# A change to a kernel

A Trainium2 kernel in raw Bass. Each change is traced through the code before it is run; then its result is given, and at the end why.

## The inputs

The reference program's inputs, by name, type and shape:

~~~text
x: float32 [4, 512, 128]
cond_1024: float32 [4, 128]
ctx_1024: float32 [4, 77, 128]
L0_xcond_attn1_wq: float32 [128, 1024]
L0_xcond_attn1_wk: float32 [128, 1024]
L0_xcond_attn1_wv: float32 [128, 1024]
L0_xcond_attn1_wo: float32 [1024, 128]
L0_xcond_attn1_bo: float32 [128]
L0_xcond_attn2_wq: float32 [128, 1024]
L0_xcond_attn2_wk: float32 [128, 1024]
L0_xcond_attn2_wv: float32 [128, 1024]
L0_xcond_attn2_wo: float32 [1024, 128]
L0_xcond_attn2_bo: float32 [128]
L0_xcond_ff_w1: float32 [128, 1024]
L0_xcond_ff_b1: float32 [1024]
L0_xcond_ff_w2: float32 [512, 128]
L0_xcond_ff_b2: float32 [128]
L0_xcond_norm1_w: float32 [128, 256]
L0_xcond_norm1_b: float32 [256]
L0_xcond_norm2_w: float32 [128, 256]
L0_xcond_norm2_b: float32 [256]
L0_xcond_norm3_w: float32 [128, 256]
L0_xcond_norm3_b: float32 [256]
L0_ffn_ln_g: float32 [128]
L0_ffn_ln_b: float32 [128]
L0_ffn_Wq: float32 [128, 1024]
L0_ffn_Wk: float32 [128, 1024]
L0_ffn_Wv: float32 [128, 1024]
L0_ffn_q_scale: float32 [16, 1, 64]
L0_ffn_k_scale: float32 [16, 1, 64]
L0_ffn_Wo: float32 [1024, 128]
L0_ffn_gate_w: float32 [128, 8]
L0_ffn_gate_b: float32 [8]
L0_ffn_w1: float32 [8, 128, 512]
L0_ffn_b1: float32 [8, 512]
L0_ffn_w2: float32 [8, 512, 128]
L0_ffn_b2: float32 [8, 128]
L1_xcond_W: float32 [128, 128]
L1_xcond_kernel: float32 [256, 384]
L1_xcond_recurrent_kernel: float32 [128, 384]
L1_xcond_bias: float32 [384]
L1_ffn_gate_w: float32 [8, 128]
L1_ffn_w1: float32 [8, 128, 512]
L1_ffn_w2: float32 [8, 512, 128]
~~~

## The kernel

This version passes the check below. Parts that the changes do not touch are left out, as marked.

~~~python
import math
from contextlib import ExitStack
import concourse.bass as bass
from concourse import mybir
F32 = mybir.dt.float32
BF16 = mybir.dt.bfloat16
U32 = mybir.dt.uint32
ALU = mybir.AluOpType
ACT = mybir.ActivationFunctionType
AX = mybir.AxisListType
P = 128
B = 4
S = 512
NT = S // P
CTX = 77
CPAD = 96
NP = 8
HD = 64
E = 8
FC = 4
TOPK = 2 * S // E
EPS, EPS_L2 = 1e-5, 1e-12
# ... lines 23 to 29 stand in the diff
LATE = {"masks": 2 * P, "ones_half": P, "cond_t": B, "norm_w": 6 * P, "norm_b": 6, "ctx_t": B * CPAD, "ctx_k": 3 * P,
        "bo1_rows": P, "bo2_rows": P, "ffb2_rows": P, "ln_cols": 2, "g_rows": P, "b_rows": P, "qk_gain": 2 * NP,
        "gate_w": E, "gate_b_rows": E, "gw2": E, "w_t": P, "k_ctx": 3 * P, "r_w": 4 * P, "x_w": 3 * P,
        "bias_rows": 3 * P, "is_key": 3, "numbers": TOPK}
class Counted:
    def __init__(self, sem):
        self.sem, self.base = sem, 0
def layer_norm(nc, ln, name, src, eps_sb, ident, rows_out=None, cols_out=None, scale=None, shift=None,
               add_to=None, gain_rows=None, bias_rows=None, per=NT, at=0, ahead=None):
    n_tiles = B * per
    with ExitStack() as ctx:
        def sb(n, shape):
            return ctx.enter_context(nc.sbuf_tensor(f"{name}_{n}", shape, F32))
        stats, mv = sb("stats", [P, n_tiles, 6]), sb("mv", [P, n_tiles, 2])
        std, rstd = sb("std", [P, n_tiles]), sb("rstd", [P, n_tiles])
        xn = rows_out if gain_rows is None and rows_out is not None else sb("xn", [P, n_tiles, P])
        tp = [ctx.enter_context(nc.psum_tensor(f"{name}_tp{b}", [P, S], F32)) for b in range(B)] if cols_out else None
        block = ctx.enter_context(nc.Block())
        def wait(eng, what, n):
            eng.wait_ge(ln[what].sem, n + ln[what].base)
        if ahead is not None:
            @block.sync
            def _(sp):
                ahead(sp)
        @block.vector
        def _(dve):
# ... lines 56 to 63 left out
            dve.reciprocal(rstd[:], std[:]).then_inc(ln["rstd"].sem, 1)
# ... lines 65 to 78 left out
        def _(act):
            wait(act, "aggr", 1)
            act.activation(std[:], mv[:, :, 1], ACT.Sqrt, bias=eps_sb).then_inc(ln["sqrt"].sem, 1)
            if cols_out is not None:
                for b in range(B):
                    wait(act, "turned", b + 1)
                    act.activation(cols_out(b), tp[b][:, 0:per * P], ACT.Identity, bias=shift(b), scale=scale(b))
# ... lines 86 to 105 left out
def attention(nc, spent, name, h_cols, y, wqkv, wo, weights, ident, out_bias=None, masks=None, norm=None, q_scale=1.0, on_pool=None, then=None):
    causal = masks is not None
    U = 2 * NT
# ... lines 109 to 116 left out
    with ExitStack() as ctx:
        def sb(n, shape, dt=F32):
            return ctx.enter_context(nc.sbuf_tensor(f"{name}_{n}", shape, dt))
        def pb(n):
            return ctx.enter_context(nc.psum_tensor(f"{name}_{n}", [P, S], F32))
        def sem(n):
            return cleared(nc, spent, f"{name}_{n}")
# ... lines 124 to 127 left out
        negmax, total, rtotal = sb("negmax", [P, U]), sb("total", [P, U]), sb("rtotal", [P, U])
        sc = [pb(f"sc{i}") for i in range(4)]
        pt = [pb(f"pt{i}") for i in range(2)]
        ot, vb = pb("ot"), pb("vb")
        s_pq, s_pk, s_pv = sem("pq"), sem("pk"), sem("pv")
        s_qe, s_ke, s_ve = sem("qe"), sem("ke"), sem("ve")
        s_sc, s_max, s_exp, s_rt, s_pn = sem("sc"), sem("max"), sem("exp"), sem("rt"), sem("pn")
# ... lines 135 to 165 left out
        def _(pe):
            def project_qk(it, pair, b):
                wait_positive(pe, s_w, pair * 16 + 16)
                wait_positive(pe, s_exp, it * U - 2)
# ... lines 170 to 177 left out
            def square_sums(it):
                wait_positive(pe, s_exp, it * U)
# ... lines 180 to 192 left out
            def scores(it, n):
                for j in range(2):
# ... lines 195 to 198 left out
                    else:
                        wait_positive(pe, s_exp, it * U + u - 3)
# ... lines 201 to 263 left out
            def turn_rows(b):
                pe.wait_ge(s_nrows, b + 1)
                pe.wait_ge(s_exp, NP * B * U)
# ... lines 267 to 275 left out
        def _(act):
# ... lines 277 to 287 left out
            def norms(it):
                for i in range(2):
                    wait_positive(act, s_ss, it * 2 + i + 1)
                    wait_positive(act, (s_qe, s_ke)[i], it)
                    act.activation(rnorm[:, i, :], sc[2 + i][:], ACT.Ln, bias=eps_l2[i],
# ... lines 293 to 295 left out
            def exponentials(it, u):
                wait_positive(act, s_max, it * U + u + 1)
                act.activation(probs[:, u % 4, 0:keys(u // 2)], sc[u % 4][:, 0:keys(u // 2)], ACT.Exp,
                               bias=negmax[:, u:u + 1], accum_out=total[:, u:u + 1]).then_inc(s_exp, 1)
# ... lines 300 to 342 left out
            for b in range(B):
                act.wait_ge(s_nturn, b + 1)
                act.activation(cols_out(b), sc[b][:], ACT.Identity, bias=shift(b), scale=scale(b))
        @block.vector
        def _(dve):
            def maximum(it, u):
                wait_positive(dve, s_sc, it * U + u + 1)
                dve.tensor_reduce(negmax[:, u:u + 1], sc[u % 4][:, 0:keys(u // 2)], axis=AX.X, op=ALU.max,
                                  negate=True).then_inc(s_max, 1)
            def normalise(it, u):
                wait_positive(dve, s_exp, it * U + u + 1)
                dve.reciprocal(rtotal[:, u:u + 1], total[:, u:u + 1]).then_inc(s_rt, 1)
                wait_positive(dve, s_rt, it * U + u + 1)
                row = probs[:, u % 4, 0:keys(u // 2)]
                dve.tensor_scalar(row, row, rtotal[:, u:u + 1], None, ALU.mult).then_inc(s_pn, 1)
# ... lines 358 to 416 left out
            else:
                dve.tensor_tensor(y[:], y[:], out_bias.rearrange("p (a d) -> p a d", a=1).broadcast_to([P, B * NT, P]),
# ... lines 419 to 427 left out
def first_causal(nc, spent, name, h_cols, y, wqkv, wo, weights, ident, masks, norm, q_scale, kc, vc):
# ... lines 429 to 433 left out
    with ExitStack() as ctx:
        def sb(n, shape, dt=F32):
            return ctx.enter_context(nc.sbuf_tensor(f"{name}_{n}", shape, dt))
        def pb(n):
            return ctx.enter_context(nc.psum_tensor(f"{name}_{n}", [P, S], F32))
        def sem(n):
            return cleared(nc, spent, f"{name}_{n}")
# ... lines 441 to 444 left out
        negmax, total, rtotal = sb("negmax", [P, 2 * B]), sb("total", [P, 2 * B]), sb("rtotal", [P, 2 * B])
        qk, sc = [pb(f"qk{i}") for i in range(2)], [pb(f"sc{j}") for j in range(2)]
        ss, vb, pt, ot = pb("ss"), pb("vb"), pb("pt"), pb("ot")
# ... lines 448 to 451 left out
        s_sc, s_max, s_exp, s_rt, s_pn, s_pt, s_pte = (sem(n) for n in ("sc", "max", "exp", "rt", "pn", "pt", "pte"))
# ... lines 453 to 464 left out
        def _(pe):
# ... lines 466 to 483 left out
            def scores(it, j):
                pe.wait_ge(s_qe, it + 1)
                pe.wait_ge(s_ke, it + 1)
                wait_positive(pe, s_exp, (it - 1) * 2 * B + (j + 1) * B)
# ... lines 488 to 542 left out
        def _(act):
# ... lines 544 to 549 left out
            def norms(it):
                for i in range(2):
                    act.wait_ge(s_ss, it * 2 + i + 1)
                    wait_positive(act, (s_qe, s_ke)[i], it)
                    act.activation(rnorm[:, i, :], ss[:], ACT.Ln, bias=eps_l2[i], scale=(q_scale ** -2, 1.0)[i]).then_inc(s_ln, 1)
                    act.wait_ge(s_ln, it * 2 + i + 1)
                    act.activation(rnorm[:, i, :], rnorm[:, i, :], ACT.Exp, scale=-0.5).then_inc(s_rn, 1)
            def exponentials(it, j):
                act.wait_ge(s_max, it * 2 + j + 1)
                wait_positive(act, s_pt, (it - 1) * 2 + j + 1)
                wait_positive(act, s_rt, (it - 1) * 2 + j + 1)
                for b in range(B):
                    u = j * B + b
                    act.activation(probs[:, j, b, :], sc[j][:, place(b)], ACT.Exp, bias=negmax[:, u:u + 1],
                                   accum_out=total[:, u:u + 1]).then_inc(s_exp, 1)
# ... lines 565 to 573 left out
        def _(pool):
            for it in range(NP):
                for j in range(2):
                    pool.wait_ge(s_rt, it * 2 + j + 1)
                    pool.tensor_tensor(probs[:, j, :, :], probs[:, j, :, :],
                                       rtotal[:, j * B:(j + 1) * B].rearrange("p (b a) -> p b a", a=1).broadcast_to([P, B, P]), ALU.mult)\
                        .then_inc(s_pn, 1)
        @block.vector
        def _(dve):
            def maximum(it, j):
                dve.wait_ge(s_sc, it * 2 + j + 1)
                wait_positive(dve, s_exp, (it - 1) * 2 * B + (j + 1) * B)
                dve.tensor_reduce(negmax[:, j * B:(j + 1) * B], per_batch(sc[j]), axis=AX.X, op=ALU.max, negate=True).then_inc(s_max, 1)
            def reciprocals(it, j):
                dve.wait_ge(s_exp, it * 2 * B + (j + 1) * B)
                wait_positive(dve, s_pn, (it - 1) * 2 + j + 1)
                dve.reciprocal(rtotal[:, j * B:(j + 1) * B], total[:, j * B:(j + 1) * B]).then_inc(s_rt, 1)
# ... lines 591 to 643 left out
def context_attention(nc, spent, name, h_cols, y, keys, outs, s_outs, ident, out_bias, then, ahead, x, x_bias):
    H = 2 * NP
    NTT = B * NT
    HALF = H // 2 * CTX
    CHUNKS = -(-H * CTX // P)
    with ExitStack() as ctx:
        def sb(n, shape):
            return ctx.enter_context(nc.sbuf_tensor(f"{name}_{n}", shape, F32))
        def sem(n):
            return cleared(nc, spent, f"{name}_{n}")
        probs, probs_t = sb("probs", [P, 3, CHUNKS * P]), sb("probs_t", [P, 2, CHUNKS, P])
        top, total, rtotal = sb("top", [P, 2, H // 2]), sb("total", [P, 2, H // 2]), sb("rtotal", [P, 2, H // 2])
        shifted = sb("shifted", [P, 2, HALF])
        sc = [ctx.enter_context(nc.psum_tensor(f"{name}_sc{i}", [P, 2 * BANK], F32)) for i in range(2)]
        pt = [ctx.enter_context(nc.psum_tensor(f"{name}_pt{i}", [P, BANK], F32)) for i in range(3)]
        po = ctx.enter_context(nc.psum_tensor(f"{name}_po", [P, BANK], F32))
        s_sc, s_top, s_shift, s_exp, s_total, s_rt, s_pn, s_pt, s_pte, s_po, s_y, s_y0, s_pad = (
            sem(n) for n in ("sc", "top", "shift", "exp", "total", "rt", "pn", "pt", "pte", "po", "y", "y0", "pad"))
# ... lines 662 to 671 left out
        def scored(u):
            return sc[u % 2][:].rearrange("p (k w) -> p k w", w=BANK)[:, :, 0:4 * CTX].rearrange("p k (h s) -> p k h s", s=CTX)
        def heads(t):
            return t.rearrange("p (h s) -> p h s", s=CTX)
        def banks(t):
            return t.rearrange("p (k h s) -> p k h s", k=2, s=CTX)
        def half_of(u):
            return probs[:, u // 2 % 3, u % 2 * HALF:(u % 2 + 1) * HALF]
        def turned(b):
            return sc[b // 2][:, b % 2 * BANK:(b % 2 + 1) * BANK]
        @block.tensor
        def _(pe):
            def scores(i):
                for half in range(2):
                    u = 2 * i + half
                    wait_positive(pe, s_shift, u - 1)
                    for k in range(2):
                        h = half * H // 2 + k * H // 4
                        last = pe.matmul(sc[u % 2][:, k * BANK:k * BANK + 4 * CTX], h_cols[:, i * P:(i + 1) * P],
# ... lines 691 to 729 left out
        def _(act):
            act.preload_act_table_set("natural_log_exp_and_others")
            for i in range(NTT + 2):
                if i < NTT:
                    for u in (2 * i, 2 * i + 1):
                        act.wait_ge(s_shift, u + 1)
                        wait_positive(act, s_pt, 3 * (i - 3) + 3)
                        act.activation(half_of(u), shifted[:, u % 2, :], ACT.Exp).then_inc(s_exp, 1)
# ... lines 738 to 744 left out
            for b in range(B):
                act.wait_ge(s_nturn, b + 1)
                act.activation(cols_out(b), turned(b), ACT.Identity, bias=shift(b), scale=scale(b))
        @block.gpsimd
        def _(pool):
            pool.memset(probs[:, :, H * CTX:CHUNKS * P], 0.0).then_inc(s_pad, 1)
            pool.tensor_tensor(x[:], x[:], x_bias.rearrange("p (a d) -> p a d", a=1).broadcast_to([P, NTT, P]), ALU.add)
# ... lines 752 to 758 left out
            for u in range(2 * NTT):
                if u in (2 * NT + 8, 4 * NT + 8):
                    deviations(u // (2 * NT) - 2)
                pool.wait_ge(s_rt, u + 1)
                row = heads(half_of(u))
                pool.tensor_tensor(row, row, rtotal[:, u % 2, :].rearrange("p (h a) -> p h a", a=1).broadcast_to([P, H // 2, CTX]),
# ... lines 765 to 768 left out
        def _(dve):
# ... lines 770 to 772 left out
            def shift(u):
                dve.wait_ge(s_top, u + 1)
                wait_positive(dve, s_exp, u - 1)
                by_head = top[:, u % 2, :].rearrange("p (k h a) -> p k h a", k=2, a=1).broadcast_to([P, 2, H // 4, CTX])
                dve.tensor_tensor(banks(shifted[:, u % 2, :]), scored(u), by_head, ALU.subtract).then_inc(s_shift, 1)
            def totals(u):
                dve.wait_ge(s_exp, u + 1)
                dve.tensor_reduce(total[:, u % 2, :], heads(half_of(u)), axis=AX.X, op=ALU.add).then_inc(s_total, 1)
            def reciprocals(u):
                dve.wait_ge(s_total, u + 1)
                wait_positive(dve, s_pn, u - 1)
                dve.reciprocal(rtotal[:, u % 2, :], total[:, u % 2, :]).then_inc(s_rt, 1)
# ... lines 785 to 804 left out
            def add_bias(b):
                out = y[:, b * NT:(b + 1) * NT, :]
                dve.tensor_tensor(out, out, out_bias.rearrange("p (a d) -> p a d", a=1).broadcast_to([P, NT, P]), ALU.add).then_inc(s_y0, 1)
# ... lines 808 to 828 left out
def feed_forward(nc, spent, h_cols, x, y, weights):
    with ExitStack() as ctx:
        def sb(n, shape):
            return ctx.enter_context(nc.sbuf_tensor(f"ff_{n}", shape, F32))
        def pb(n):
            return ctx.enter_context(nc.psum_tensor(f"ff_{n}", [P, S], F32))
        def sem(n):
            return cleared(nc, spent, f"ff_{n}")
        w1_sb, b1_sb, w2_sb, s_w = weights
        gate, hidden = sb("gate", [P, 2, S]), sb("hidden", [P, FC, S])
        up, gt, down = [pb("up0"), pb("up1")], [pb("gt0"), pb("gt1")], pb("down")
# ... lines 840 to 860 left out
        def _(act):
            act.wait_ge(s_w, 48)
            with act.Fori(0, B) as b:
                for f in range(FC):
# ... lines 865 to 867 left out
                    act.activation(gate[:, f % 2, :], gt[f % 2][:], ACT.Gelu, bias=b1_sb[:, FC + f:FC + f + 1])\
# ... lines 869 to 886 left out
def first_experts(nc, spent, name, h_cols, acc, gates, w1, w2, weights):
    w1_sb, w2_sb, b1_sb, s_w, s_b1 = weights
    RING = len(s_w)
    with ExitStack() as ctx:
        def pb(n):
            return ctx.enter_context(nc.psum_tensor(f"{name}_{n}", [P, S], F32))
        def sem(n):
            return cleared(nc, spent, f"{name}_{n}")
        hidden = ctx.enter_context(nc.sbuf_tensor(f"{name}_hidden", [P, 2, FC, S], F32))
        up, down = [pb("up0"), pb("up1")], [pb("down0"), pb("down1")]
# ... lines 897 to 927 left out
        def _(act):
            act.wait_ge(s_b1, 16)
            for n in range(E * FC):
# ... lines 931 to 933 left out
                act.activation(hidden[:, e % 2, f, :], up[n % 2][:], ACT.Gelu_apprx_tanh, bias=b1_sb[:, e, f:f + 1]).then_inc(s_gelu, 1)
# ... lines 935 to 944 left out
def best_experts(nc, name, h_cols, h_rows, x, gw, ident, numbers, known, scratch, w1, w2, out, s_out):
    UNITS, RING = E * B, 8
    with ExitStack() as ctx:
        def sb(n, shape, dt=F32):
            return ctx.enter_context(nc.sbuf_tensor(f"{name}_{n}", shape, dt))
        def pb(n):
            return ctx.enter_context(nc.psum_tensor(f"{name}_{n}", [P, S], F32))
        def sem(n):
            return ctx.enter_context(nc.semaphore(f"{name}_{n}"))
        shifted, expd, probs = (sb(n, [P, B, E]) for n in ("shifted", "expd", "probs"))
        top, total, rtotal = (sb(n, [P, B]) for n in ("top", "total", "rtotal"))
# ... lines 956 to 964 left out
        turned, up, down, sums = ([pb(f"{n}{k}") for k in range(2)] for n in ("turned", "up", "down", "sums"))
        s_w, s_fetch = [sem(f"w{k}") for k in range(2)], [sem(f"fetch{k}") for k in range(RING)]
        s_added = [sem(f"added{k}") for k in range(B // 2)]
        (s_copy, s_fill, s_lg, s_step, s_exp, s_tiles, s_tp, s_best, s_places, s_float, s_lists, s_merge, s_slots, s_turn, s_tokens, s_up, s_gelu,
         s_down, s_result, s_numbers, s_spread, s_sums, s_summed) = (
            sem(n) for n in ("copy", "fill", "lg", "step", "exp", "tiles", "tp", "best", "places", "float", "lists", "merge", "slots", "turn", "tokens",
# ... lines 971 to 1016 left out
        def _(pe):
            def fill_in(n):
                for _ in range(n):
                    pe.matmul(sums[0][:], fill[:, 0:P], fill[:], start=True, stop=True)
# ... lines 1021 to 1044 left out
            for r in range(4, TOPK // 8):
                pe.wait_ge(s_best, r)
                fill_in(2)
# ... lines 1048 to 1051 left out
            fill_in(14)
# ... lines 1053 to 1073 left out
        def _(act):
            act.wait_ge(s_step, 2)
            act.activation(expd[:], shifted[:], ACT.Exp).then_inc(s_exp, 1)
# ... lines 1077 to 1081 left out
        def _(dve):
            def spread_of(x):
                return x[:].rearrange("p (t a) -> p t a", a=1).broadcast_to([P, B, E])
# ... lines 1085 to 1108 left out
            dve.wait_ge(s_exp, 1)
            dve.tensor_reduce(total[:], expd[:], axis=AX.X, op=ALU.add).then_inc(s_step, 1)
            dve.wait_ge(s_step, 3)
            dve.reciprocal(rtotal[:], total[:]).then_inc(s_step, 1)
            dve.wait_ge(s_step, 4)
            dve.tensor_tensor(probs[:], expd[:], spread_of(rtotal), ALU.mult).then_inc(s_tiles, 1)
# ... lines 1115 to 1154 left out
def gating(nc, name, h_cols, gates, gw, gb_rows, ident, acc, b2, per=NT):
    NTT = B * per
    with ExitStack() as ctx:
        def sb(n, shape):
            return ctx.enter_context(nc.sbuf_tensor(f"{name}_{n}", shape, F32))
        def pb(n):
            return ctx.enter_context(nc.psum_tensor(f"{name}_{n}", [P, S], F32))
        def sem(n):
            return ctx.enter_context(nc.semaphore(f"{name}_{n}"))
        logits, shifted = sb("logits", [P, NTT, E]), sb("shifted", [P, NTT, E])
        expd = sb("expd", [P, NTT, E])
        top, total, rtotal = sb("top", [P, NTT]), sb("total", [P, NTT]), sb("rtotal", [P, NTT])
        lg = pb("lg")
        tp = [pb(f"tp{i}") for i in range(4)]
        s_lg, s_step, s_exp, s_g, s_tp, s_ev, s_mm = (sem(n) for n in ("lg", "step", "exp", "g", "tp", "ev", "mm"))
# ... lines 1170 to 1187 left out
        def _(act):
            act.wait_ge(s_step, 3)
            act.activation(expd[:], shifted[:], ACT.Exp).then_inc(s_exp, 1)
        @block.vector
        def _(dve):
# ... lines 1193 to 1200 left out
            if gb_rows is not None:
                bias = gb_rows.rearrange("p (a e) -> p a e", a=1).broadcast_to([P, NTT, E])
                mine(dve.tensor_tensor(logits[:], raw, bias, ALU.add))
# ... lines 1204 to 1206 left out
            def spread(x):
                return x.rearrange("p (t a) -> p t a", a=1).broadcast_to([P, NTT, E])
            mine(dve.tensor_tensor(shifted[:], logits[:], spread(top[:]), ALU.subtract))
            dve.wait_ge(s_exp, 1)
            mine(dve.tensor_reduce(total[:], expd[:], axis=AX.X, op=ALU.add))
            mine(dve.reciprocal(rtotal[:], total[:]))
            dve.tensor_tensor(g3, expd[:], spread(rtotal[:]), ALU.mult).then_inc(s_g, 1)
            dve.wait_ge(s_tp, 1)
            for b in range(B):
                last = dve.tensor_copy(gates_t[:, b * per * P:(b + 1) * per * P], tp[b][0:E, 0:per * P])
            last.then_inc(s_ev, 1)
            dve.wait_ge(s_mm, 1)
            for b in range(B):
                dve.tensor_copy(acc[:, b * NT:b * NT + per, :], tp[b][:, 0:per * P].rearrange("p (t d) -> p t d", d=P))
def recurrence_tables(nc, name, ctx_t, ctx_k, w_t, k_ctx, bias_rows, is_key, score_w, gate_w):
    with ExitStack() as ctx:
        s_mm = ctx.enter_context(nc.semaphore(f"{name}_mm"))
        ps = [ctx.enter_context(nc.psum_tensor(f"{name}_ps{i}", [P, BANK], F32)) for i in range(4)]
        block = ctx.enter_context(nc.Block())
        @block.tensor
        def _(pe):
            pe.matmul(ps[0][:, 0:B * CPAD], w_t, ctx_t, start=True, stop=True).then_inc(s_mm, 1)
            for k in range(3):
                pe.matmul(ps[1 + k][:, 0:3 * P], ctx_k[:, k * P:(k + 1) * P], k_ctx, start=True, stop=True)\
                  .then_inc(s_mm, 1)
        @block.vector
        def _(dve):
            dve.wait_ge(s_mm, 1)
            dve.tensor_copy(score_w, ps[0][:, 0:B * CPAD])
            for k in range(3):
                dve.wait_ge(s_mm, 2 + k)
# ... lines 1238 to 1248 stand in the diff
            return ctx.enter_context(nc.sbuf_tensor(f"gru_{n}", [P, w], dt))
        def pb(n):
            return ctx.enter_context(nc.psum_tensor(f"gru_{n}", [P, BANK], F32))
        def sem(n):
            return ctx.enter_context(nc.semaphore(f"gru_{n}"))
        def tile(n, *shape):
            return ctx.enter_context(nc.sbuf_tensor(f"bg_{n}", [P, *shape], F32))
        def late_sem(n):
            return ctx.enter_context(nc.semaphore(f"bg_{n}"))
        h0, states = sb("h0", B), sb("states", 2 * 3 * B)
        p_t = sb("p_t", 3 * B)
        negmax, rtotal = sb("negmax", 1), sb("rtotal", 1)
        own = sb("own", 4 * 64)
        pre_r, pre_z, th_r, c_in = sb("pre_r", 32), sb("pre_z", 32), sb("th_r", 64), sb("c_in", 64)
        th_z, th_z_t, cand, factors, terms = sb("th_z", 32), sb("th_z_t", 32), sb("cand", 32), sb("factors", 3 * B), sb("terms", 96)
# ... lines 1264 to 1275 stand in the diff
        w1, b1, w2, wqkv, wo, kc, vc, masks, qk_gain, gw, gb_rows, b2 = (later[n] for n in (
            "w1", "b1", "w2", "wqkv", "wo", "kc", "vc", "masks", "qk_gain", "gate_w", "gate_b_rows", "b2"))
        bk_in, bk_pair, bk_turn, bk_out = pb("bg_in"), [pb("bg_pair0"), pb("bg_pair1")], pb("bg_turn"), pb("bg_out")
        RING = 3
        w1_sb, w2_sb, b1_sb = tile("w1", RING, FC * P), tile("w2", RING, FC, P), tile("b1", E, FC)
        u, sq, hid = tile("u", 3, S), tile("sq", 2, S), tile("hid", 2, S)
        half_gates = tile("half_gates", B * NT * E)
        s_w = [late_sem(f"w{i}") for i in range(RING)]
        s_b1, s_up, s_bu, s_bsq, s_poly, s_arg, s_bth, s_hid, s_down, s_acc = (
            late_sem(n) for n in ("b1", "up", "u", "sq", "poly", "arg", "th", "hid", "down", "acc"))
        xn = tile("xn", B, P)
        stats, mv, var, rstd, nshift, power = (tile(n, *k) for n, k in (
            ("stats", (B, 6)), ("mv", (B, 2)), ("var", (B,)), ("rstd", (B,)), ("shift", (B,)), ("power", (B,))))
        logits, shifted, expd, gate = (tile(n, B, E) for n in ("logits", "shifted", "expd", "gate"))
        LISTS, UNITS, ROUNDS = NT - 1, E * B, TOPK // 8
        choice_probs, choice_shifted = (sq[:, 0, LISTS * UNITS * i:LISTS * UNITS * (i + 1)].rearrange("p (t e) -> p t e", e=E) for i in range(2))
        choice_top, choice_sum, choice_rsum = (sq[:, 1, LISTS * B * i:LISTS * B * (i + 1)] for i in range(3))
        ranked = [u[0:UNITS, i, 0:LISTS * P] for i in range(2)]
        best, best_up, places_up = (hid[0:UNITS, 0, TOPK * i:TOPK * (i + 1)] for i in range(3))
        places = ctx.enter_context(nc.sbuf_tensor("bg_places", [UNITS, TOPK], U32))
        s_hturn, s_hadd, s_jcols, s_clogits, s_cstep, s_cexp, s_cturn, s_cbest, s_cplaces, s_crev, s_clists, s_ctaken = (
            late_sem(n) for n in ("hturn", "hadd", "jcols", "clogits", "cstep", "cexp", "cturn", "cbest", "cplaces", "crev", "clists", "ctaken"))
        known_gate, known_token = later["known"]
        top, gsum, rgsum = (tile(n, B) for n in ("top", "gsum", "rgsum"))
        gates_t = ctx.enter_context(nc.sbuf_tensor("bg_gates_t", [E, B * P], F32))
# ... lines 1301 to 1316 left out
        C, U = E * FC, NP * B
# ... lines 1318 to 1386 left out
        def _(sp):
# ... lines 1388 to 1397 left out
            sp.dma_start(h0[:], h0_t).then_inc(s_load, 16)
# ... lines 1399 to 1408 left out
        def _(pe):
            def fill_in(n, bank):
                pe.matmul(bank[:, 2 * P:2 * P + n], fill[:, 0:P], fill[:, 0:n], start=True, stop=True)
            def gate_products(bank, lo, hi):
                for k in range(3):
                    for c in range(4):
                        last = pe.matmul(bank[32 * c:32 * c + B, 0:hi - lo], p_t[:, B * k:B * k + B],
                                         gate_w[:, k, GATE_ALL * c + lo:GATE_ALL * c + hi], start=k == 0, stop=k == 2,
                                         tile_position=(0, 32 * c))
                return last
# ... lines 1419 to 1588 left out
                        busy = True
                for at, g in gating_at(t, 5):
                    gate_logits(at, g)
                    busy = True
                for at, g in gating_at(t, 8):
                    turn_gates(at, g)
                    busy = True
                for at, g in gating_at(t, 9):
                    gate_biases(at, g)
                    busy = True
                for g in history_at(t, 0):
                    turn_history(g)
                    busy = True
                for at, do in ((CHOICE, choice_logits), (CHOICE + 7, turn_choice), (TURN, turn_lists)):
                    if t == at:
                        do()
                        busy = True
                return busy
            pe.wait_ge(s_init, n_init)
            for t in range(S):
                busy = t and after_gates(t - 1)
                wait_positive(pe, s_prez, t)
                wait_positive(pe, s_xt, t // P)
                for c in range(4):
                    pe.matmul(ps_own[32 * c:32 * c + B, 0:96], x_t[:, B * t:B * (t + 1)], x_w[:, c, :], start=True, stop=False,
                              tile_position=(0, 32 * c), skip_group_check=True)
                pe.matmul(ps_t, mask_l, mask_r, start=True, stop=False, skip_group_check=True)
                if not busy:
                    for i in range(3):
                        fill_in(2 * P, ps_sr)
                pe.wait_ge(s_h, t + 1)
                for b in range(B):
                    last = pe.matmul(ps_s[32 * b:32 * b + 32, :], state(t)[:, b:b + 1].broadcast_to([P, 32]), score_w[:, b, 0:CTX + 1],
                                     start=True, stop=True, tile_position=(0, 32 * b))
                last.then_inc(s_score, 1)
                for k in range(3):
                    for b in range(B):
                        last = pe.matmul(ps_t[32 * b:32 * b + 32, B * k:B * k + B], score_w[:, b, 32 * k:32 * k + 32], state(t),
                                         start=False, stop=True, tile_position=(0, 32 * b), skip_group_check=True)
                last.then_inc(s_turnedmm, 1)
                for c in range(4):
                    last = pe.matmul(ps_own[32 * c:32 * c + B, :], state(t), h_w[:, c, :], start=False, stop=True,
# ... lines 1631 to 1637 stand in the diff
        @block.scalar
        def _(act):
            def unit_input(g, n, m):
                act.wait_ge(s_up, m + 1)
                wait_positive(act, s_hid, m - 2)
                if n == 0:
                    act.wait_ge(s_val, g * U)
                act.activation(u[:, m % 3, :], bk_in[:], ACT.Identity, bias=b1_sb[:, n // FC, n % FC:n % FC + 1]).then_inc(s_bu, 1)
            def square(g, n, m):
                act.wait_ge(s_bu, m + 1)
                wait_positive(act, s_bth, m - 1)
                act.activation(sq[:, m % 2, :], u[:, m % 3, :], ACT.Square).then_inc(s_bsq, 1)
            def tangent(g, n, m):
                act.wait_ge(s_arg, m + 1)
                wait_positive(act, s_hid, m - 1)
                if n < 2:
                    act.wait_ge(s_add, g * U)
                act.activation((bk_turn, bk_out)[m % 2][:], sq[:, m % 2, :], ACT.Tanh).then_inc(s_bth, 1)
            def normalise(at, norm, j):
                act.wait_ge(s_rstd, 4 * at + 4)
                act.activation(normed(norm)[:, j, :], source(norm)[:, j, :], ACT.Identity, bias=nshift[:, j:j + 1],
                               scale=rstd[:, j:j + 1]).then_inc(s_norm, 1)
            def take_rows(at, norm):
                g, which = norm
                act.wait_ge(s_turn, 1 + sum(w != "h" for _, w in NORMS[:at]))
                if which == "g":
                    act.activation(tokens[:, :, g * P:(g + 1) * P], bk_turn[:].rearrange("p (b t) -> p b t", t=P), ACT.Identity,
                                   bias=bias, scale=gain).then_inc(s_cols, 1)
# ... lines 1666 to 1699 left out
            def exponentials(g, n, m, j):
                act.wait_ge(s_amax, 2 * m + j + 1)
                wait_positive(act, s_apt, 2 * (m - 1) + j + 1)
                act.activation(probs[:, j, 0:(g + 1) * P], bk_pair[j][:, 0:(g + 1) * P], ACT.Exp, bias=amax[:, j:j + 1],
# ... lines 1704 to 1763 left out
            act.wait_ge(s_init, n_init)
            act.wait_ge(s_b1, 16)
            act.activation(cand[:], th_r[:, 0:32], ACT.Exp).then_inc(s_table, 1)
            act.wait_ge(s_table, 1)
            for t in range(S):
                act.wait_ge(s_max, t + 1)
                act.wait_ge(s_turnedmm, t + 1)
                act.activation(p_t[:], ps_t, ACT.Exp, bias=negmax[:, 0:1]).then_inc(s_exp, 1)
                after_exp(t)
                act.wait_ge(s_prer, t + 1)
                act.activation(th_r[:, 1:64:2], pre_r[:], ACT.Tanh, scale=0.5).then_inc(s_thr, 1)
                act.wait_ge(s_prez, t + 1)
# ... lines 1776 to 1779 left out
                act.activation(factors[:, 2:3 * B:3], th_z_t[:, 0:B], ACT.Copy, bias=0.5, scale=-0.5).then_inc(s_onez, 1)
                after_candidate(t)
        @block.gpsimd
        def _(pool):
# ... lines 1784 to 1837 left out
            pool.wait_ge(s_init, n_init)
            for t in range(S):
                pool.wait_ge(s_h, t + 1)
                pool.tensor_tensor(terms[:, 0:3 * B].rearrange("p (b k) -> p b k", k=3)[:, :, 1:3],
                                   state(t).rearrange("p (b a) -> p b a", a=1).broadcast_to([P, B, 2]),
# ... lines 1843 to 1849 left out
        def _(dve):
# ... lines 1851 to 1881 left out
            def spread_rows(of):
                return of[:].rearrange("p (t a) -> p t a", a=1).broadcast_to([P, B, E])
            def gate_bias(at, g):
                dve.wait_ge(s_lg, at + 1)
                dve.tensor_tensor(logits[:], bk_pair[1][:, 0:B * E].rearrange("p (t e) -> p t e", e=E),
                                  gb_rows.rearrange("p (a e) -> p a e", a=1).broadcast_to([P, B, E]), ALU.add).then_inc(s_gstep, 1)
# ... lines 1888 to 1896 left out
            def gate_reciprocals(at, g):
                dve.wait_ge(s_gstep, 6 * at + 4)
                dve.reciprocal(rgsum[:], gsum[:]).then_inc(s_gstep, 1)
# ... lines 1900 to 1910 left out
            def scale_rows(g, n, m):
# ... lines 1912 to 1914 left out
                dve.tensor_tensor(rows[:].rearrange("p (h d) -> p h d", d=HD), bk_in[:, 0:2 * P].rearrange("p (h d) -> p h d", d=HD),
                                  rn[:].rearrange("p (h a) -> p h a", a=1).broadcast_to([P, 4, HD]), ALU.mult).then_inc(s_rows, 1)
# ... lines 1917 to 1933 left out
            def spread_choice(of):
                return of.rearrange("p (t a) -> p t a", a=1).broadcast_to([P, LISTS * B, E])
# ... lines 1936 to 1946 left out
            def choice_reciprocals():
                dve.wait_ge(s_cstep, 3)
                dve.reciprocal(choice_rsum, choice_sum).then_inc(s_cstep, 1)
# ... lines 1950 to 2015 left out
                    statistics(at, norm, 3)
                for at, norm in norms_at(t, 1):
                    moments(at, norm, 2)
                    moments(at, norm, 3)
                for first, do in ((6, gate_maximum), (7, gate_sums), (8, gate_product)):
                    for at, g in gating_at(t, first):
                        do(at, g)
                for g in history_at(t, 1):
                    add_states(g)
                for at, do in ((CHOICE + 1, choice_maximum), (CHOICE + 2, choice_shift), (CHOICE + 4, choice_sums), (CHOICE + 5, choice_reciprocals),
                               (CHOICE + 6, choice_product), (CHOICE + 8, take_choice), (TURN + 1, take_lists)):
                    if t == at:
                        do()
                for step, do in enumerate((round_maximum, round_replace, round_index)):
                    for r in round_at(t, step):
                        do(r)
                if REVERSE <= t < REVERSE + 8:
                    reverse_eights(t - REVERSE)
            dve.memset(power[:], -0.5).then_inc(s_init, 1)
            dve.memset(inverse[:], -1.0).then_inc(s_init, 1)
            dve.tensor_scalar(q_gain10[:], qk_gain[:, 0:NP], QK_SCALE, None, ALU.mult).then_inc(s_init, 1)
            dve.memset(th_r[:], 0.0).then_inc(s_init, 1)
            dve.memset(terms[:], 0.0).then_inc(s_init, 1)
            dve.memset(factors[:, 0:3 * B:3], 0.0)
            dve.memset(factors[:, 1:3 * B:3], 1.0).then_inc(s_init, 1)
            dve.memset(signs[:, 0:2 * B:2], -1.0)
# ... lines 2042 to 2050 stand in the diff
            dve.tensor_scalar(halved, halved, 0.5, None, ALU.mult).then_inc(s_init, 1)
            dve.wait_ge(s_init, n_init)
            dve.wait_ge(s_load, 16)
            dve.tensor_copy(state(0), h0[:]).then_inc(s_h, 1)
            for t in range(S):
                before_maximum(t)
                dve.wait_ge(s_score, t + 1)
                dve.tensor_reduce(negmax[:], ps_s[:, 0:CTX], axis=AX.X, op=ALU.max, negate=True).then_inc(s_max, 1)
# ... lines 2059 to 2066 stand in the diff
                                         op0=ALU.mult, op1=ALU.add).then_inc(s_prer, 1)
                dve.wait_ge(s_cmm, t + 1)
                dve.scalar_tensor_tensor(out=own[:, 193:256:2], in0=ps_c, scalar=rtotal[:, 0:1], in1=own[:, 64:128:2],
                                         op0=ALU.mult, op1=ALU.add).then_inc(s_u, 1)
                dve.wait_ge(s_zmm, t + 1)
                dve.scalar_tensor_tensor(out=pre_z[:], in0=ps_z, scalar=rtotal[:, 0:1], in1=own[:, 128:192:2],
                                         op0=ALU.mult, op1=ALU.add).then_inc(s_prez, 1)
                dve.wait_ge(s_thr, t + 1)
                dve.wait_ge(s_u, t + 1)
                dve.tensor_tensor_scan(c_in[:], th_r[:], own[:, 192:256], 0.0, ALU.mult, ALU.add).then_inc(s_cin, 1)
                dve.wait_ge(s_thz, t + 1)
                dve.wait_ge(s_olds, t + 1)
                if t:
                    dve.wait_ge(s_hist, t)
                dve.transpose(th_z_t[:], th_z[:]).then_inc(s_tz, 1)
                dve.wait_ge(s_cand, t + 1)
                dve.transpose(terms[:, 0:96:3], cand[:]).then_inc(s_tc, 1)
                dve.wait_ge(s_tc, t + 1)
                dve.wait_ge(s_onez, t + 1)
                at = (t + 1) % 2 * 3 * B
                dve.tensor_tensor_scan(states[:, at:at + 3 * B], factors[:], terms[:, 0:3 * B], 0.0, ALU.mult, ALU.add)\
                   .then_inc(s_h, 1)
def add_history(nc, x, history, ident):
    with ExitStack() as ctx:
        s_tp = ctx.enter_context(nc.semaphore("hist_tp"))
        tp = ctx.enter_context(nc.psum_tensor("hist_tp", [P, S], F32))
# ... lines 2093 to 2104 left out
def norm_twice(nc, spent, name, x, eps_twice, ident, cols_out, gain, bias, ahead):
    n_tiles = B * NT
    with ExitStack() as ctx:
        def sb(n, shape):
            return ctx.enter_context(nc.sbuf_tensor(f"{name}_{n}", shape, F32))
        def sem(n):
            return cleared(nc, spent, f"{name}_{n}")
        stats, mv = sb("stats", [P, n_tiles, 6]), sb("mv", [P, n_tiles, 2])
        std, rstd, xn = sb("std", [P, n_tiles]), sb("rstd", [P, n_tiles]), sb("xn", [P, n_tiles, P])
        tp = [ctx.enter_context(nc.psum_tensor(f"{name}_tp{b}", [P, S], F32)) for b in range(B)]
# ... lines 2115 to 2120 left out
        def _(dve):
# ... lines 2122 to 2129 left out
            dve.reciprocal(rstd[:], std[:]).then_inc(s_rstd, 1)
# ... lines 2131 to 2143 left out
        def _(act):
            act.wait_ge(s_aggr, 1)
            act.activation(std[:], mv[:, :, 1], ACT.Sqrt, bias=eps_twice, scale=1.0 + EPS).then_inc(s_sqrt, 1)
            for b in range(B):
                act.wait_ge(s_turned, b + 1)
                act.activation(cols_out(b), tp[b][:], ACT.Identity, bias=bias(b), scale=gain(b))
def front(nc, spent, x, y, cols_out, eps, ident, s_late, n_late, narrow, columns, tables, ahead):
# ... lines 2151 to 2153 left out
    with ExitStack() as ctx:
        def sb(n, shape):
            return ctx.enter_context(nc.sbuf_tensor(f"front_{n}", shape, F32))
        def pb(n):
            return ctx.enter_context(nc.psum_tensor(f"front_{n}", [P, BANK], F32))
        def sem(n):
            return cleared(nc, spent, f"front_{n}")
        stats, mv = sb("stats", [P, n_tiles, 6]), sb("mv", [P, n_tiles, 2])
        std, rstd, xn = sb("std", [P, 2, n_tiles]), sb("rstd", [P, 2, n_tiles]), sb("xn", [P, n_tiles, P])
        k_sb, v_sb = sb("k_sb", [P, 2, B, CTX]), sb("v_sb", [P, 2, B, CTX])
        pk, pv, tp = pb("pk"), pb("pv"), [pb("tp0"), pb("tp1")]
        pa, po = [pb("pa0"), pb("pa1")], [pb("po0"), pb("po1")]
# ... lines 2166 to 2169 left out
        context = ctx_cols.rearrange("p (b s) -> p b s", s=CPAD)[:, :, 0:CTX]
        n_out = B * CTX
        def by_key(bank):
            return bank[:, 0:n_out].rearrange("p (b s) -> p b s", s=CTX)
        @block.sync
        def _(sp):
            ahead(sp)
            for h in range(H):
                sp.wait_ge(s_ot, h + 1)
                sp.dma_start(scratch[:, h * CTX:(h + 1) * CTX, :].rearrange("b k n -> k b n"), raw[:, :, h, :]).then_inc(s_raw, 16)
        @block.tensor
        def _(pe):
# ... lines 2182 to 2201 left out
            for pair in range(NP):
# ... lines 2203 to 2214 left out
                for b in range(B):
                    for j in range(2):
                        last = pe.matmul(po[j][0:CTX, b * P:(b + 1) * P], v_sb[HD * j:HD * j + HD, slot, b, :],
# ... lines 2218 to 2224 left out
        def _(act):
            def take_columns(b):
                act.wait_ge(s_turned, b + 1)
                act.wait_ge(s_columns, 1)
                act.activation(cols_out(b), tp[b % 2][:], ACT.Identity, bias=columns_of[:, B + b:B + b + 1],
                               scale=columns_of[:, b:b + 1]).then_inc(s_cols, 1)
            act.wait_ge(s_aggr, 1)
            act.activation(std[:, 0, :], mv[:, :, 1], ACT.Sqrt, bias=eps[0]).then_inc(s_sqrt, 1)
            act.activation(std[:, 1, :], mv[:, :, 1], ACT.Sqrt, bias=eps[1], scale=1.0 + EPS).then_inc(s_sqrt, 1)
            for pair in range(NP):
# ... lines 2235 to 2241 left out
                for j in range(2):
                    act.activation(raw[:, :, 2 * pair + j, :], po[j][0:CTX, :].rearrange("p (b n) -> p b n", n=P), ACT.Copy).then_inc(s_ot, 1)
# ... lines 2244 to 2246 left out
        def _(pool):
            pool.memset(outs[:, :, H * CTX // P, :], 0.0)
# ... lines 2249 to 2252 left out
        def _(dve):
# ... lines 2254 to 2261 left out
            dve.reciprocal(rstd[:], std[:]).then_inc(s_rstd, 1)
# ... lines 2263 to 2282 left out
def program(nc, a, out):
    with ExitStack() as ctx:
# ... lines 2285 to 2307 left out
        cross_keys = cross.enter_context(nc.sbuf_tensor("cross_keys", [P, B, 2 * NP, CTX], F32))
        cross_outs = cross.enter_context(nc.sbuf_tensor("cross_outs", [P, B, -(-2 * NP * CTX // P), P], F32))
        s_outs = cleared(nc, spent, "cross_outs_in")
        scratch = nc.dram_tensor("cross_scratch", (B, 2 * NP * CTX, P), F32).ap()
# ... lines 2312 to 2314 left out
        raw = tabled.enter_context(nc.sbuf_tensor("ctab_raw", [CTX, B, 2 * NP, P], F32))
# ... lines 2316 to 2330 left out
        g_rows = c["g_rows"].rearrange("p (a d) -> p a d", a=1).broadcast_to([P, B * NT, P])
        b_rows = c["b_rows"].rearrange("p (a d) -> p a d", a=1).broadcast_to([P, B * NT, P])
# ... lines 2333 to 2337 left out
        gain, bias = (lambda b: c["ln_cols"][:, 0:1]), (lambda b: c["ln_cols"][:, 1:2])
# ... lines 2339 to 2344 left out
        def load_first(weights, wqkv, wo):
            def load(sp):
                sp.dma_start(weights[0][:], wqkv[0]).then_inc(weights[2], 16)
                sp.dma_start(weights[1][:], wo[0]).then_inc(weights[3], 16)
            return load
# ... lines 2350 to 2356 left out
        def read_outs(pool):
            whole = 2 * NP * CTX // P
            pool.wait_ge(s_raw, 16 * 2 * NP)
            for b in range(B):
                pool.dma_start(cross_outs[:, b, 0:whole, :], scratch[b, 0:whole * P, :].rearrange("(c p) n -> p c n", p=P)).then_inc(s_outs, 16)
                pool.dma_start(cross_outs[0:2 * NP * CTX - whole * P, b, whole, :], scratch[b, whole * P:2 * NP * CTX, :]).then_inc(s_outs, 16)
# ... lines 2363 to 2383 left out
        with ExitStack() as own:
            kc = own.enter_context(nc.sbuf_tensor("keys", [P, NP, B, 3 * P], F32))
            vc = own.enter_context(nc.sbuf_tensor("values", [P, NP, B, 3, P], F32))
            first = own.enter_context(ExitStack())
            weights = pair_weights("causal")
            norm_twice(nc, spent, "ln_ef", x, c["eps"][:, 5:6], ident, by_batch, gain, bias, load_first(weights, a["wqkv3"], a["wo3"]))
# ... lines 2390 to 2393 left out
            moe = own.enter_context(ExitStack())
# ... lines 2395 to 2403 left out
            layer_norm(nc, ln, "ln_g", y, eps, ident, scale=gain, shift=bias, per=HEAD, cols_out=lambda b: h_cols[:, b * S:b * S + HEAD * P],
# ... lines 2405 to 2412 left out
            x_t = own.enter_context(nc.sbuf_tensor("x_t", [P, S * B], F32))
            score_w = own.enter_context(nc.sbuf_tensor("score_w", [P, B, CPAD], F32))
            gate_w = own.enter_context(nc.sbuf_tensor("ctx_gate_w", [P, 3, 4 * GATE_ALL], F32))
# ... lines 2416 to 2420 left out
            recurrence_tables(nc, "tables", c["ctx_t"], c["ctx_k"], c["w_t"], c["k_ctx"],
                              c["bias_rows"], c["is_key"], score_w[:].rearrange("p b s -> p (b s)"), gate_w)
            later = {"h_cols": h_cols[:], "x": x, "y": y, "g_rows": g_rows[:, 0:B, :],
                     "b_rows": b_rows[:, 0:B, :], "gain": c["ln_cols"][:, 0:1], "bias": c["ln_cols"][:, 1:2], "ident": ident,
# ... lines 2425 to 2433 left out
def laid_out(np, i):
# ... lines 2435 to 2444 left out
    for n, w in ((1, "attn1"), (2, "attn2")):
        a[f"bo{n}_rows"] = np.broadcast_to(f[f"{x0}{w}_bo"], (P, P))
# ... lines 2447 to 2455 left out
    a["ffb2_rows"] = np.broadcast_to(f[x0 + "ff_b2"], (P, P))
    a["ln_cols"] = np.stack([f["L0_ffn_ln_g"], f["L0_ffn_ln_b"]], 1)
    a["g_rows"] = np.broadcast_to(f["L0_ffn_ln_g"], (P, P))
    a["b_rows"] = np.broadcast_to(f["L0_ffn_ln_b"], (P, P))
    a["qk_gain"] = np.concatenate([f[f"L0_ffn_{n}_scale"].reshape(NP, P).T for n in "qk"], 1)
    a["gate_w"], a["gate_b_rows"] = f["L0_ffn_gate_w"], np.broadcast_to(f["L0_ffn_gate_b"], (P, E))
# ... lines 2462 to 2464 left out
    ctx_t[:, :, :CTX] = f["ctx_1024"].transpose(2, 0, 1)
# ... lines 2466 to 2471 left out
    a["bias_rows"] = np.broadcast_to(chunks(f["L1_xcond_bias"], [1, 2, 0]).reshape(3 * P), (P, 3 * P))
# ... lines 2473 to 2475 left out
    a["eps"] = np.broadcast_to(np.array([EPS, EPS_L2, 1.0, 0.0, EPS_L2 / QK_SCALE ** 2, EPS ** 2], np.float32), (P, 6))
# ... lines 2477 to 2480 left out
    a["mask_l"] = np.stack([group == b for b in range(B)] + [64 + row >= CTX]).astype(np.float32)
    a["mask_r"] = np.where(np.stack([batch != b for b in range(B)] + [chunk == 2]), -1e30, 0.0).astype(np.float32)
    a["is_key"] = (32 * np.arange(3)[None, :] + row[:, None] < CTX).astype(np.float32)
    a["numbers"] = np.broadcast_to(np.arange(1, TOPK + 1).astype(np.float32), (P, TOPK))
# ... lines 2485 to 2501 left out
~~~

## The check

Each version is built for the chip and then run in the instruction-level simulator with its race detector on. The run must end, and the outputs must be finite and agree with the reference within bounds. A version can fail by a data race, a semaphore race, a deadlock, NaN or inf, wrong values, a read of memory that it has not written, or a refusal by the build. The simulator fills memory that was never written with NaN and refuses most reads of bytes that still belong to an earlier tile. The race detector takes semaphore waits and drains, with what follows from them, as order. Queue order serves between TensorE's matmuls and transposes, except in the row-tile case below; on another engine it does not order a compute instruction's write after an earlier compute instruction's read, whatever the distance. It also counts as data races, when nothing orders them, two engines on one PSUM bank and 32-partition quadrant, reads included; two matmuls from different row tiles of one tiling mode into one bank and quadrant; and two Pool instructions in which different Q7 cores both read or both write the same 16 partitions, the cores being counted from each operand's start partition. A wait on an engine's compute instruction covers its earlier compute instructions. Most reads of SBUF or PSUM bytes last written under another tensor's name are refused, padding included.

## Change 1, to the kernel above

~~~diff
--- before.py
+++ after.py
@@ -23,7 +23,7 @@
 QK_SCALE = 10.0
 BANK = 512
 HEAD = 1
-GATE_C, GATE_Z, GATE_ALL = 34, 66, 98
+GATE_R, GATE_C, GATE_Z, GATE_ALL = 2, 34, 66, 98
 GELU_LINEAR = (2 / math.pi) ** 0.5
 GELU_CUBE = 0.044715 * GELU_LINEAR
 EARLY = {"ident": P, "eps": 6}
@@ -1238,11 +1238,11 @@
                 by_chunk = gate_w[:, k, :].rearrange("p (c g) -> p c g", c=4)
                 bias = bias_rows.rearrange("p (c g) -> p c g", c=4)
                 product = ps[1 + k][:, 0:3 * P].rearrange("p (c g) -> p c g", c=4)
-                dve.scalar_tensor_tensor(out=by_chunk[:, :, 0:32], in0=bias[:, :, 0:32], scalar=is_key[:, k:k + 1],
+                dve.scalar_tensor_tensor(out=by_chunk[:, :, GATE_R:GATE_C], in0=bias[:, :, 0:32], scalar=is_key[:, k:k + 1],
                                          in1=product[:, :, 0:32], op0=ALU.mult, op1=ALU.add)
                 dve.scalar_tensor_tensor(out=by_chunk[:, :, GATE_C:GATE_ALL], in0=bias[:, :, 32:96], scalar=is_key[:, k:k + 1],
                                          in1=product[:, :, 32:96], op0=ALU.mult, op1=ALU.add)
-                dve.tensor_copy(by_chunk[:, :, 32:GATE_C], is_key[:, k:k + 1].rearrange("p (a b) -> p a b", a=1).broadcast_to([P, 4, 2]))
+                dve.tensor_copy(by_chunk[:, :, 0:GATE_R], is_key[:, k:k + 1].rearrange("p (a b) -> p a b", a=1).broadcast_to([P, 4, 2]))
 def recurrence(nc, x_t, score_w, gate_w, h_w, x_w, mask_l, mask_r, h0_t, later):
     with ExitStack() as ctx:
         def sb(n, w, dt=F32):
@@ -1264,12 +1264,12 @@
         signs = sb("signs", 2 * B)
         fill = sb("fill", 2 * P, BF16)
         ps_sr, ps_tc, ps_oz = pb("ps_sr"), pb("ps_tc"), pb("ps_oz")
-        ps_s, ps_r, ps_total = ps_sr[:, 0:CTX + 1], ps_sr[:, P:P + GATE_C], ps_sr[:, P + 32:P + 33]
+        ps_s, ps_r, ps_totals = ps_sr[:, 0:CTX + 1], ps_sr[:, P:P + 32], ps_tc[:, 192:192 + GATE_R]
         ps_t, ps_c = ps_tc[:, 0:3 * B], ps_tc[:, P:P + 32]
         ps_own, ps_z = ps_oz[:, 0:P], ps_oz[:, P:P + 32]
-        (s_init, s_load, s_table, s_score, s_turnedmm, s_ownmm, s_rmm, s_cmm, s_zmm, s_max, s_exp, s_rt, s_own, s_prer, s_thr, s_prez,
+        (s_init, s_load, s_table, s_score, s_turnedmm, s_ownmm, s_total, s_rmm, s_cmm, s_zmm, s_max, s_exp, s_rt, s_own, s_prer, s_thr, s_prez,
          s_thz, s_u, s_cin, s_cand, s_tz, s_onez, s_tc, s_h, s_olds, s_hist) = (
-            sem(n) for n in ("init", "load", "table", "score", "turnedmm", "ownmm", "rmm", "cmm", "zmm", "max", "exp", "rt", "own",
+            sem(n) for n in ("init", "load", "table", "score", "turnedmm", "ownmm", "total", "rmm", "cmm", "zmm", "max", "exp", "rt", "own",
                              "prer", "thr", "prez", "thz", "u", "cin", "cand", "tz", "onez", "tc", "h", "olds", "hist"))
         h_cols, x, y, g_rows, b_rows, gain, bias, ident = (later[n] for n in (
             "h_cols", "x", "y", "g_rows", "b_rows", "gain", "bias", "ident"))
@@ -1631,7 +1631,8 @@
                                      tile_position=(0, 32 * c), skip_group_check=True)
                 last.then_inc(s_ownmm, 1)
                 pe.wait_ge(s_exp, t + 1)
-                gate_products(ps_r, 0, GATE_C).then_inc(s_rmm, 1)
+                gate_products(ps_totals, 0, GATE_R).then_inc(s_total, 1)
+                gate_products(ps_r, GATE_R, GATE_C).then_inc(s_rmm, 1)
                 gate_products(ps_c, GATE_C, GATE_Z).then_inc(s_cmm, 1)
                 pe.wait_ge(s_own, t + 1)
                 gate_products(ps_z, GATE_Z, GATE_ALL).then_inc(s_zmm, 1)
@@ -2042,9 +2043,8 @@
             dve.memset(signs[:, 1:2 * B:2], 1.0).then_inc(s_init, 1)
             dve.memset(fill[:], 1.0).then_inc(s_init, 1)
             dve.memset(ps_oz[:], 0.0).then_inc(s_init, 1)
-            dve.memset(ps_tc[:], 0.0).then_inc(s_init, 1)
-            dve.memset(ps_sr[:, 0:P + 32], 0.0)
-            dve.memset(ps_sr[:, P + 32:BANK], 1.0).then_inc(s_init, 1)
+            dve.memset(ps_tc[:], 1.0).then_inc(s_init, 1)
+            dve.memset(ps_sr[:], 0.0).then_inc(s_init, 1)
             dve.memset(own[:], 0.0).then_inc(s_init, 1)
             halved = h_w[:, :, 32:64]
             dve.tensor_scalar(h_w[:, :, 96:P], h_w[:, :, 96:P], 0.5, None, ALU.mult).then_inc(s_init, 1)
@@ -2059,8 +2059,9 @@
                 after_maximum(t)
                 dve.wait_ge(s_ownmm, t + 1)
                 dve.tensor_copy(own[:, 0:256:2], ps_own).then_inc(s_own, 1)
+                dve.wait_ge(s_total, t + 1)
+                dve.reciprocal(rtotal[:], ps_totals[:, 0:1]).then_inc(s_rt, 1)
                 dve.wait_ge(s_rmm, t + 1)
-                dve.reciprocal(rtotal[:], ps_total).then_inc(s_rt, 1)
                 dve.wait_ge(s_rt, t + 1)
                 dve.wait_ge(s_own, t + 1)
                 dve.scalar_tensor_tensor(out=pre_r[:], in0=ps_r[:, 0:32], scalar=rtotal[:, 0:1], in1=own[:, 0:64:2],
~~~

### Trace

1. The diff, hunk by hunk.
 - Constants: adds `GATE_R = 2`. The gate columns become 0:2, 2:34, 34:66 and 66:98.
 - `recurrence_tables`: in `gate_w`, the first 32 gate columns move to 2:34 and the key flag moves from 32:34 to 0:2.
 - `recurrence` names: `ps_r` shrinks to `ps_sr[:, 128:160]`. `ps_total` (bank `ps_sr`, column 160) becomes `ps_totals = ps_tc[:, 192:194]`. Semaphore `s_total` is new.
 - TensorE loop: the single product 0:34 into `ps_sr` becomes a 2-column product into `ps_tc`, then a 32-column product into `ps_sr`.
 - Start fills: `ps_tc` gets 1.0 throughout and `ps_sr` gets 0.0 throughout.
 - VectorE loop: `reciprocal` reads `ps_totals` after `s_total`, before the wait on `s_rmm`.

2. Table columns. `gate_w[:, k, :]` is 4 * 98 wide and is viewed per chunk as 98 columns. The writes are `[:, :, GATE_R:GATE_C]` (2:34, 32 wide, matching `bias[:, :, 0:32]`), `[:, :, 34:98]` (64 wide, matching 32:96) and `[:, :, 0:GATE_R]` (2 wide, matching the broadcast `[P, 4, 2]`). Together they cover 0..97 with no gap or overlap. `gate_products` reads `gate_w[:, k, GATE_ALL * c + lo:GATE_ALL * c + hi]`: for c = 3, lo = 0, hi = 2 that is 294:296, the two flag columns of chunk 3. For 2:34 it is 296:328, the first gate's columns. Layout and readers agree, so the values come out right here.

3. Semaphore names and counts. The tuple gains `s_total` after `s_ownmm`, and the string list gains `"total"` after `"ownmm"`, so the positions match. The old start code gave one `s_init` increment for `ps_tc` and one for the `ps_sr` pair. The new code gives one for `memset(ps_tc[:], 1.0)` and one for `memset(ps_sr[:], 0.0)`. The increments reaching `n_init` do not change.

4. Do the reads find defined data? `reciprocal(rtotal[:], ps_totals[:, 0:1])` reads 128 partitions, while `gate_products` names only `bank[32 * c:32 * c + B, ...]`, four rows per quadrant. The other 28 rows of column 192 keep the 1.0 of the fill, so 1/1 is finite. `ps_r` is read over all 128 rows at 128:160; its unnamed rows are 0.0. `ps_c` at `ps_tc[:, 128:160]` now has 1.0 in its unnamed rows instead of 0.0; those flow into `own[:, 193:256:2]` as finite numbers in rows other than 32c..32c+3. How later lines drop such rows is partly left out, but the transposes are followed by reads such as `th_z_t[:, 0:B]`, that is, only the first four columns of each block. No NaN arises from this.

5. Accumulation bits in bank `ps_tc`. In trip t the bank receives `matmul(ps_t, mask_l, mask_r, start=True)`, then twelve `start=False` products into `ps_t`, then totals with `start=k == 0`, then `ps_c` likewise. The Trainium skill's PSUM page says a starting matmul clears bits over the whole bank in the quadrants it writes, not the data. The totals' start comes after `ps_t`'s last product, so no partial sum of `ps_t` is lost. Per c, the three k products of totals run together, and each c sits in its own quadrant. `ps_c` starts after all of totals, whose sums are complete. Data in 192:194 survive the clear. The sums are sound.

6. ScalarE against the new write into `ps_tc`. `act.activation(p_t[:], ps_t, ACT.Exp, ...)` reads that bank and increments `s_exp`. TensorE has `pe.wait_ge(s_exp, t + 1)` just before `gate_products(ps_totals, 0, GATE_R)`. That wait closes it.

7. VectorE's new read of `ps_tc` against TensorE. Bank `ps_tc` spans all 128 partitions, so each quadrant is shared by columns 0:12, 128:160 and 192:194. At t = 0, TensorE issues in order:
 - `pe.wait_ge(s_exp, 1)`
 - `gate_products(ps_totals, 0, GATE_R).then_inc(s_total, 1)`, bank `ps_tc`, quadrants 0..3
 - `gate_products(ps_r, GATE_R, GATE_C).then_inc(s_rmm, 1)`, bank `ps_sr`
 - `gate_products(ps_c, GATE_C, GATE_Z).then_inc(s_cmm, 1)`, bank `ps_tc`, quadrants 0..3
 - `pe.wait_ge(s_own, 1)`

 VectorE issues `dve.wait_ge(s_total, 1)`, then `dve.reciprocal(rtotal[:], ps_totals[:, 0:1]).then_inc(s_rt, 1)`, reading bank `ps_tc` in all four quadrants.

 Is the reciprocal ordered against the twelve `ps_c` matmuls? Reciprocal after them would need a wait on `s_cmm` or something later from TensorE; VectorE's wait on `s_cmm` stands after `pre_r`. Reciprocal before them would need TensorE to wait on `s_rt` or something later from VectorE between `ps_totals` and `ps_c`; the printed lines there hold no wait at all. The `s_own` wait comes after `ps_c`, and the `s_own` increment precedes the reciprocal in any case. Nothing orders the pair.

8. Does the interposed `ps_r` product help? It puts twelve small matmuls between, which is only time. In the old code the reciprocal read `ps_total` in bank `ps_sr` after `s_rmm`, while `ps_c` went to the other bank `ps_tc`, and the next write of `ps_sr` lay behind `wait_positive(pe, s_prez, t)`. The move of the total into the bank of `ps_c` removes that separation. Different columns do not save it: the PSUM page states that two engines on the same bank and quadrant collide whatever the address, and the check counts this as a data race.

9. Middle and last trips. At t = 200 the pair is the same with values 201; at t = 511 with 512. The pair between trips is closed: the mask matmul into `ps_t` at t + 1 follows the wait for `s_prez` to reach t + 1, which VectorE posts after the reciprocal and after the read of `ps_c`.

10. Remaining places. The new read of `ps_r` still follows `dve.wait_ge(s_rmm, t + 1)`, and the `rtotal` use follows `dve.wait_ge(s_rt, t + 1)`. Rewriting `rtotal` at t + 1 follows `s_total`, which TensorE posts after its `s_prez` wait, later than the last use of `rtotal`. No cycle is made: TensorE does not wait on `s_rt` in these lines. Operands are legal: fp32 PSUM, one PSUM input per VectorE instruction, 2 columns ending at 194 of 512.

11. Weighing. Values, counts, initial contents and progress hold. The fault is the unordered pair of step 7, present on every trip from the first and on every schedule, since no wait exists for the detector to take as order. The forecast is a data race: a PSUM bank conflict in `ps_tc` between the VectorE `reciprocal` and the TensorE `ps_c` products.

Verdict before the run: it fails with a data race (chance of passing: 4 in 100).

### Result

The version failed with a data race.

~~~text
PsumBankConflict: PSUM bank conflict (core 0): DVE READ(gru_ps_tc) and the earlier PE WRITE(gru_ps_tc) both use PSUM bank 1, partitions 0-31, and nothing orders them: the earlier instruction is PE instruction #3879 and engine DVE is only synchronized with PE instructions through #3862.
Prior Instruction I-10899 :  PE Matmult out=[dt.float32@gru_ps_tc_set+128:[[512, 4], [1, 32]]] in=[dt.float32@ctx_gate_w_set+426:[[1176, 128], [1, 32]], dt.float32@gru_p_t_set+4:[[12, 128], [1, 4]]] start_tensor_calc=False stop_tensor_calc=False tile_size=(128, 32) tile_position=(0, 0) 
Current Instruction I-68507 : DVE Reciprocal wait:S[gru_total]>=1 out=[dt.float32@gru_rtotal_set:[[1, 128], [1, 1]]] in=[dt.float32@gru_ps_tc_set+192:[[512, 128], [1, 1]]]  update:S[gru_rt]++1
~~~

## Trying a fix

Step 7 found this. PE #3879, the `ps_c` product at column 128 of `gru_ps_tc`, meets the DVE reciprocal at column 192, ordered only through #3862 by `gru_total`. TensorE must wait for `s_rt` before `ps_c`; all three recurrence banks carry gate traffic.

~~~diff
--- before.py
+++ after.py
@@ -1634,4 +1634,5 @@
                 gate_products(ps_totals, 0, GATE_R).then_inc(s_total, 1)
                 gate_products(ps_r, GATE_R, GATE_C).then_inc(s_rmm, 1)
+                pe.wait_ge(s_rt, t + 1)
                 gate_products(ps_c, GATE_C, GATE_Z).then_inc(s_cmm, 1)
                 pe.wait_ge(s_own, t + 1)
~~~

The reciprocal posts `s_rt` once per trip, so count t + 1 puts its read before `ps_c`. It needs only `s_total` and VectorE work already required by `s_own`, so no cycle forms. The next `s_rt` increment follows the next `s_total`, hence this wait. The total and `ps_r` still precede the wait. A second fault hidden in left-out lines is the remaining risk, and it looks small. Chance of passing: 90 in 100.

The patched version passed the check.

The run confirms that the added wait clears the race and that the outputs agree; the patched version was not run on a chip. It cures the fault. TensorE gives up overlap of `ps_c` with the reciprocal and with the earlier `s_own` copy. "must wait for `s_rt` before `ps_c`" is too strong: a wait for `s_cmm` before the reciprocal would also order the pair. With the total in `ps_oz`, unnamed rows filled with 1.0, the waits by the printed lines would be `s_own` before the total's products and `s_rt` before `ps_z`. Neither was run.

## Why change 1 failed

The rule is on the Trainium skill's PSUM page: two engines that access one bank and quadrant at the same time collide, even at different columns. Before the change the total and `ps_c` lay in different banks, and the wait for `s_rmm` covered that trip's last product into the total's bank. By that page, overlap on a chip raises an error and mostly gives wrong reads, so a chip is exposed to harm.

The trace in hindsight. The cause reached was the reported one. Step 7 decided it, and step 8 rightly set aside the twelve `ps_r` products as time only. Step 5 says "the three k products of totals run together", which is false: in `gate_products` the loop `for k in range(3)` is outside `for c in range(4)`, so products of one c stand four instructions apart. Its conclusion still holds, because each c has its own quadrant. Step 4 rested partly on left-out lines about how unnamed rows are dropped. The failing result stopped at the race; the patched version, with the same columns and fills, gave values within bounds, which bears out the conclusions of steps 4 and 5.

To carry over. When a PSUM result is moved to another bank, list every access of another engine to that bank in the quadrants that the reader or writer of the result touches, and look for waits that order each pair, whichever comes first; other columns and matmuls in between give no order.
